# A change to a kernel

A Trainium2 kernel in raw Bass. Each change is traced through the code before it is run; then its result is given, and at the end why.

## The inputs

The reference program's inputs, by name, type and shape:

~~~text
x: float32 [64, 64, 16, 16]
L0_conv_gamma1: float32 [64]
L0_conv_beta1: float32 [64]
L0_conv_w1: float32 [64, 64, 3, 3]
L0_conv_gamma2: float32 [64]
L0_conv_beta2: float32 [64]
L0_conv_w2: float32 [64, 64, 3, 3]
L0_conv_pat: int32 [3, 3]
L0_ffn_router_w: float32 [8, 64]
L0_ffn_w1: float32 [8, 682, 64]
L0_ffn_w2: float32 [8, 64, 682]
L0_ffn_w3: float32 [8, 682, 64]
~~~

## The kernel

This version passes the check below. Parts that the changes do not touch are left out, as marked.

~~~python
from contextlib import ExitStack
import concourse.bass as bass
from concourse import mybir
ALU = mybir.AluOpType
ACT = mybir.ActivationFunctionType
AX = mybir.AxisListType
F32 = mybir.dt.float32
F32R = mybir.dt.float32r
BF16 = mybir.dt.bfloat16
I32 = mybir.dt.int32
ROUND = 1.5 * 2.0 ** 23
LEVELS = 15.0
NOT_CHOSEN = -1e30
def conv_moe_kernel(nc, x, gamma1, beta1, w1, gamma2, beta2, w2, pat, router_w, ew1, ew2, ew3, out):
    N, C, H, W = x.shape
    E, HID, _ = ew1.shape
    HW = H * W
    HALF = N // 2
    S = 512
    IMG = S // HW
    NS = HALF * HW // S
    G = S // 128
    GH = 2 * G
    NP = NS // 2
    GP = 2 * GH
    TOK = N * HW
    TAPS = 9
    ROW = C + 4
    T = 512
    TH = T // 2
    REG = TOK + T
    DUMMY = E * REG
    SNAPS = tuple(range(4, NS + 1))
    FULL = [(2 * TOK * n // NS - E * (T - 1)) // T // 4 * 4 for n in SNAPS]
    ROWS_AHEAD, ROWS_PER_TILE = 100, 4.5
    RING = 16
    NF = FULL[-1]
    HALVES_NEEDED = (2 * TOK - NF * T) // TH + E - 1
    NH = ((2 * TOK - NF * T) // TH + E - 1 + 1) // 2 * 2
    NT = NF + NH // 2
    MAP_HALVES = NF - 4
    HT = HID // 128
    HR = HID - HT * 128
    KT = HT + 1
    WST = KT * 128
    LV = len(SNAPS)
# ... lines 47 to 50 left out
    xs = nc.dram_tensor("expert_rows", [E * REG + TH, ROW], F32).ap()
    yout = nc.dram_tensor("result_rows", [2 * TOK, C], F32).ap()
    wsc = nc.dram_tensor("expert_w13", [E * 128, WST], F32).ap()
    w2sc = nc.dram_tensor("expert_w2", [E * 128, KT * C], F32).ap()
    with ExitStack() as ctx:
        def sb(name, shape, dt=F32):
            return ctx.enter_context(nc.sbuf_tensor(name, shape, dt))
        def sem(name):
            return ctx.enter_context(nc.semaphore(name))
        bank = [ctx.enter_context(nc.psum_tensor(f"bank{i}", [128, 512], F32)) for i in range(8)]
# ... lines 61 to 65 left out
        before = sb("before", [128, 128], BF16)
# ... lines 67 to 78 left out
        rows_all = yb[:, :].rearrange("p (s g r) -> p s g r", s=NS, g=GH)
        cb = sb("conv1_all", [128, NS * S])
        gb = sb("gamma_beta", [128, 4])
        bn = sb("bn_stats", [128, 2, NS, 6])
        mv = sb("bn_mean_var", [128, 2, 2])
        mv2 = sb("bn_moments", [128, 2, 2])
# ... lines 85 to 94 left out
        wblk = sb("conv_w_blocks", [128, 2, TAPS, 128], BF16)
        qt = [sb(f"quant_tmp{u}", [128, S]) for u in range(2)]
        qpad = [sb(f"quant_padded{u}", [128, IMG, H + 2, W + 2], BF16) for u in range(2)]
        sq = sb("squares", [128, 2, S])
        wide = sb("rstd_wide", [128, GP, C])
        st = sb("stats", [128, 4, GP])
        x1 = [sb(f"x1_{u}", [128, S]) for u in range(2)]
        slot_f = sb("slot_f", [128, 2, GP])
        slot_all = sb("slot_all", [128, NS, 2 * GH], I32)
        token = sb("token_no", [128, GP])
        rw = sb("router_rows", [E, C])
        rwm = sb("router_mean", [E, 1])
        rwc = sb("router_centred", [E, 2, C])
        rwt = sb("router_T", [128, 2 * E])
        lg = sb("logits", [128, GP, E])
        top2 = sb("second_minus_first", [128, GP])
        gsum = sb("gate_sum", [128, 2, GP])
        ra = sb("route_a", [128, GP, E])
        rb = sb("route_b", [128, GP, E])
        rk = sb("route_slots", [128, 2, GP, E])
        m1 = sb("route_max", [128, GP])
        mm = sb("route_pref", [128, GP])
        oh = sb("one_hot", [128, 2, GP, E])
        chosen = sb("chosen", [128, GP + 1, E], BF16)
        pos = sb("positions", [128, GP + 1, E])
        base = sb("base", [128, E])
        bases = sb("base_by_stripe", [128, NS, E])
        counts = bases[:, SNAPS[0] - 1:NS, :]
        tm = sb("tile_map_work", [128, 8, LV, E])
        run = sb("tile_map_sums", [128, 2, 2 * LV * E])
# ... lines 125 to 139 left out
        free = [0]
        def carve(*shape):
            n = 1
            for d in shape:
                n *= d
            v = cb[:, free[0]:free[0] + n]
            free[0] += n
            assert free[0] <= NS * S
            if len(shape) == 1:
                return v
            names = "abc"[:len(shape)]
            return v.rearrange(f"p ({' '.join(names)}) -> p {' '.join(names)}",
                               **{names[i]: shape[i] for i in range(1, len(shape))})
# ... lines 153 to 191 left out
        wb_rdy = sem("conv_w_blocks_ready")
        agg_rdy = sem("moments_ready")
        pr_rdy = sem("moments_paired")
        bsd_rdy = sem("bn_sd_ready")
        bva_rdy = sem("bn_var_ready")
        aff_rdy = sem("affine_ready")
        y_cen = sem("centred_copied")
        st_rdy = sem("norm_stats_ready")
        q_rdy = sem("quant_affine_ready")
        qp_rdy = sem("quant_padded_ready")
        cv_rdy = sem("conv_ready")
        c1_rdy = sem("conv1_copied")
        x1_rdy = sem("x1_ready")
        x1_kept = sem("x1_kept")
        rT_rdy = sem("rows_turned")
        lg_rdy = sem("logits_ready")
        rn_rdy = sem("rows_normed")
        rs_rdy = sem("row_squares_ready")
        rsd_rdy = sem("row_sd_ready")
# ... lines 211 to 222 left out
        w_out = sem("w_out")
        ex_rdy = sem("exp_ready")
        ex_go = sem("exp_go")
        dummy_out = sem("dummy_out")
        map_rdy = sem("map_cols_ready")
# ... lines 228 to 251 left out
        def wait_apart(eng, sem_, value):
            eng.wait_ge(sem_, value)
            eng.sem_inc(passed, 1)
        def stripe(t, s):
            return t[:, bass.ds(s * S, S)]
        def pipelined(eng, front, back, n):
            def two(i):
                for u in range(2):
                    front(i + u + 2, u)
                    back(i + u, u)
            front(0, 0)
            front(1, 1)
            two(0)
            with eng.Fori(1, n // 2 - 1) as turn:
                two(2 * turn)
            back(n - 2, 0)
            back(n - 1, 1)
        def pairs(eng, step):
            step(0, first=True)
            with eng.Fori(1, NP - 2) as p:
                step(p)
            step(NP - 2, last=2)
            step(NP - 1, last=1)
        def tiles(eng, tile):
            for v in range(4):
# ... lines 277 to 288 left out
            tile(NT - 3, 1, (1, 1, 1))
            tile(NT - 2, 2, (1, 1, 1), last=2)
            tile(NT - 1, 3, (1, 1, 1), last=1)
        conv_ps = [bank[0], bank[1]]
        w_bf = [bank[6 + k][:, 128:512].bitcast(BF16)[:, 0:TAPS * C] for k in range(2)]
        h1_ps, h3_ps, y_ps = bank[0:3], bank[3:6], bank[6]
        turn_ps = bank[7]
        def w_bank(b):
            return bank[6 + b % 2]
        cen_ps, bc_ps, var_ps = [bank[0:2], bank[2:4]], bank[4:6], bank[6:8]
        wmt_ps, wma_ps = bank[5][0:2, 0:C], bank[5][0:C, C:C + 2]
        sqs = [sq[:, :, :], cb[:, 0:2 * S].rearrange("p (u n) -> p u n", u=2)]
        rT_ps, lg_ps, pos_ps = bank[2:4], bank[4][:, 0:GP * E], bank[5][:, 0:(GP + 1) * E]
        fin_ps = [bank[0:2], bank[2:4]]
        NSMALL = 2 + 1 + 1
        block = ctx.enter_context(nc.Block())
        @block.sync
        def _(sp):
            for p in range(NP):
                if p >= 2:
                    sp.wait_ge(x_in[p % 2], 32 * (p // 2))
                for h in range(2):
                    sp.dma_start(xb[64 * h:64 * h + 64, 2 * S * p:2 * S * (p + 1)]
                                 .rearrange("c (i p) -> c i p", i=2 * IMG), xv[h, p]).then_inc(x_in[p % 2], 16)
                if p == 1:
                    for k, w in enumerate((w1, w2)):
# ... lines 315 to 325 left out
            def weights_in(e):
                for k, w in enumerate((ew1, ew3)):
                    we = w.rearrange("e h c -> e (h c)")
                    sp.dma_start(wr[:, :, k, :],
                                 we[bass.ds(e, 1), 0:HT * 128 * C].rearrange("a (p t c) -> (a p) t c", p=128, t=HT)
                                 ).then_inc(w_in, 16)
                    for h in range(2):
                        sp.dma_start(wt[TAIL3 * k:TAIL3 * k + HR, h, :],
                                     we[bass.ds(e, 1), HT * 128 * C:HID * C].rearrange("a (p n) -> (a p) n", p=HR)
                                     ).then_inc(w_in, 16)
            def weights2_in(e):
                sp.dma_start(wr2[:], ew2[bass.ds(e, 1), :, :].rearrange("a c h -> (a c) h")).then_inc(w2_in, 16)
            def weights_out(e):
                sp.dma_start(wsc[bass.ds(e * 128, 128), :], wstk[:]).then_inc(w_out, 16)
                sp.dma_start(w2sc[bass.ds(e * 128, 128), :], w2s[:].rearrange("p k c -> p (k c)")).then_inc(w_out, 16)
            weights_in(0)
            weights2_in(0)
# ... lines 343 to 354 left out
            def scattered(stripes):
                for u in range(2):
                    sp.wait_ge(scat[u], 16 * 2 * GH * ((stripes + 1 - u) // 2))
            def load_rows(j, u, two=0):
                sp.wait_ge(split_rdy, j + 1)
                n = T >> two
                for i in range(1 + two):
                    at = tmap[0:1, two, bass.ds(2 * j - 2 * NF + i if two else j, 1)]
                    src = sp.value_load(at, min_val=0, max_val=DUMMY if two else DUMMY - T)
                    sp.dma_start(xrow[u][:, 2 * i:2 * i + n // 128, :],
                                 xs[bass.ds(src, n), :].rearrange("(p g) c -> p g c", g=n // 128)
                                 ).then_inc(xr_in[i][u], 16)
            def load_weights(j, u, two=0, first=False):
                for i in range(1 + two):
                    at = tmap[0:1, 2 + two, bass.ds(2 * j - 2 * NF + i if two else j, 1)]
                    exp = sp.value_load(at, min_val=0, max_val=(E - 1) * 128)
                    if not first and i == 0:
                        sp.wait_ge(h3_rdy, KT * j - KT)
                    sp.dma_start(wbuf[i][u], wsc[bass.ds(exp, 128), :]).then_inc(wt_in[i][u], 16)
                    if not first and i == 0:
                        sp.wait_ge(w2_rdy, KT // 2 * j - KT // 2 + 2)
                    sp.dma_start(w2buf[i][u].rearrange("p k c -> p (k c)"), w2sc[bass.ds(exp, 128), :]
                                 ).then_inc(w2t_in[i][u], 16)
            def pad(e):
                end = sp.value_load(ends[0:1, e:e + 1], min_val=0, max_val=DUMMY - TH)
                sp.dma_start(xs[bass.ds(end, TH), :].rearrange("(p g) c -> p g c", g=2), pad_rows[:]).then_inc(pad_out, 16)
            scattered(SNAPS[0])
            load_rows(0, 0)
# ... lines 383 to 402 left out
            for v in range(4):
                sp.wait_ge(y_out[v], 64 * (NT // 4) - (32 if v == 3 else 0))
            for p in range(NP):
                for k in range(2):
# ... lines 407 to 409 left out
            for p in range(NP):
                sp.wait_ge(o_rdy, 2 * p + 6)
                for h in range(2):
                    sp.dma_start(outv[h, p], xb[64 * h:64 * h + 64, 2 * S * p:2 * S * (p + 1)]
                                 .rearrange("c (i p) -> c i p", i=2 * IMG)).then_inc(o_out, 16)
            sp.wait_ge(o_out, 32 * NP)
        @block.gpsimd
        def _(pool):
            def made(ins, n=[0]):
                n[0] += 1
                ins.then_inc(p_step, 1)
                pool.wait_ge(p_step, n[0])
# ... lines 422 to 442 left out
            def residual(s):
                pool.wait_ge(y_rdy, s + 2)
                nc.gpsimd.dma_start(stripe(xb, s), stripe(yb, s), accum_op=ALU.add).then_inc(x_res, 16)
# ... lines 446 to 453 left out
            def scatter_row(i):
                s, k, g = i // (2 * GH), i % (2 * GH) // GH, i % GH
                u = s % 2
                if i % (2 * GH) == 0:
                    wait_apart(pool, slot_rdy, s + 1)
                    if s >= 2:
                        wait_apart(pool, scat[u], (s - u) * 128)
                nc.gpsimd.indirect_dma_start(
                    xs, bass.IndirectOffsetOnAxis(ap=slot_all[:, s, k * GH + g:k * GH + g + 1], axis=0),
                    rows_all[:, s, g, :], None).then_inc(scat[u], 16)
            def scatter_y(j, v):
                wait_apart(pool, yr_sb, j + 3)
                if j >= 4:
                    wait_apart(pool, y_out[v], 64 * (j // 4))
                for g in range(4 if j < NT - 1 else 2):
                    nc.gpsimd.indirect_dma_start(
                        yout, bass.IndirectOffsetOnAxis(ap=dest_all[:, j, g:g + 1], axis=0),
                        yrow[j % RING][:, g, :], None, bounds_check=2 * TOK - 1, oob_is_err=False
                    ).then_inc(y_out[v], 16)
# ... lines 473 to 481 left out
        def _(act):
# ... lines 483 to 487 left out
            def square(p):
                v = p % 2
                for u in range(2):
                    s = 2 * p + u
                    act.wait_ge(cen_rdy, s + 1)
                    if u == 0:
                        act.wait_ge(var_rdy, p)
                    nc.scalar.activation(sqs[v][:, u, :], cen_ps[v][u][:], ACT.Square).then_inc(sq_rdy, 1)
                    nc.scalar.activation(stripe(yb, s), cen_ps[v][u][:], ACT.Copy).then_inc(y_cen, 1)
            def sd(p):
                act.wait_ge(sd_rdy, 2 * p + 1)
                nc.scalar.activation(st[:, 1, :], st[:, 0, :], ACT.Sqrt).then_inc(sd_rdy, 1)
# ... lines 500 to 520 left out
            def blocks(k):
                act.wait_ge(wT_rdy, k + 1)
                turned = w_bf[k].rearrange("p (t c) -> p t c", t=TAPS)
                nc.scalar.activation(wblk[0:64, k, :, 0:64], turned[0:64], ACT.Copy)
                nc.scalar.activation(wblk[64:128, k, :, 64:128], turned[64:128], ACT.Copy).then_inc(wb_rdy, 1)
            square(0)
            square(1)
# ... lines 528 to 536 left out
            def affine(l, s, u):
                act.wait_ge(qp_rdy, s + l * NS + 1)
                nc.scalar.activation(qt[u][:], stripe(cb if l else yb, s), ACT.Relu,
                                     bias=aff[:, l, 1:2], scale=aff[:, l, 0:1]).then_inc(q_rdy, 1)
            def keep_conv1(s, u):
                act.wait_ge(cv_rdy, s + 3)
                nc.scalar.activation(stripe(cb, s), conv_ps[u][:], ACT.Copy).then_inc(c1_rdy, 1)
            act.wait_ge(bva_rdy, 1)
            nc.scalar.activation(bt[:, 0, 1:2], bt[:, 0, 0:1], ACT.Sqrt).then_inc(bsd_rdy, 1)
            act.wait_ge(aff_rdy, 1)
            pipelined(act, lambda s, u: affine(0, s, u), keep_conv1, NS)
            act.wait_ge(bva_rdy, 2)
            nc.scalar.activation(bt[:, 1, 1:2], bt[:, 1, 0:1], ACT.Sqrt).then_inc(bsd_rdy, 1)
            act.wait_ge(aff_rdy, 2)
            def load_table(f):
                k = (ACT.Sqrt, ACT.Exp, ACT.Silu).index(f)
                nc.scalar.activation(table_first[:, k:k + 1], half_col[:, 0:1], f)
            def keep_x1(p):
                for u in range(2):
                    s = 2 * p + u
                    act.wait_ge(x1_rdy, s + 3)
                    nc.scalar.activation(stripe(xb, s), x1[u][:], ACT.Copy).then_inc(x1_kept, 1)
            def squares(p):
                for u in range(2):
                    act.wait_ge(rT_rdy, 2 * p + u + 1)
                    nc.scalar.activation(sq[:, u, :], rT_ps[u][:], ACT.Square).then_inc(rs_rdy, 1)
            def exps(p):
                act.wait_ge(ex_go, p + 1)
                nc.scalar.activation(lg[:], lg[:], ACT.Exp)
                nc.scalar.activation(top2[:], top2[:], ACT.Exp).then_inc(ex_rdy, 1)
            def route(p, first=False, last=0):
                act.wait_ge(rsd_rdy, 2 * p + 1)
                nc.scalar.activation(st[:, 1, :], st[:, 0, :], ACT.Sqrt).then_inc(rsd_rdy, 1)
                load_table(ACT.Exp)
                if not last:
                    for u in range(2):
                        affine(1, 2 * p + 4 + u, u)
                if not first:
                    wait_apart(act, w_out, 32 * p)
                for b in range(2):
                    n = min(512, WST - 512 * b)
                    act.wait_ge(wt_ps, 3 * p + b + 1)
                    nc.scalar.activation(wstk[:, 512 * b:512 * b + n], w_bank(b)[:, 0:n],
                                         ACT.Copy).then_inc(wt_sb, 1)
                act.wait_ge(wt_ps, 3 * p + 3)
                nc.scalar.activation(w2s[:, 0:HT, :].rearrange("p k c -> p (k c)"), w_bank(2)[:, 0:HT * C],
                                     ACT.Copy)
                nc.scalar.activation(w2s[0:HR, HT, :], w_bank(2)[0:HR, HT * C:KT * C],
                                     ACT.Copy).then_inc(wt_sb, 1)
                if first:
                    exps(p)
                if last != 1:
                    keep_x1(p + 1)
                if not first:
                    exps(p)
                if last != 1:
                    squares(p + 1)
                    load_table(ACT.Sqrt)
            for s in range(4):
                affine(1, s, s % 2)
            keep_x1(0)
            squares(0)
            pairs(act, route)
            load_table(ACT.Silu)
            def silu(j, k):
                act.wait_ge(h1_rdy, KT * j + k + 1)
                if k < HT:
                    nc.scalar.activation(sbuf[k % 3], h1_ps[k % 3][:], ACT.Silu).then_inc(silu_rdy, 1)
                    return
                nc.scalar.activation(sbuf[k % 3][0:HR, 0:TH], h1_ps[k % 3][0:HR, 0:TH], ACT.Silu)
                act.wait_ge(h3_rdy, KT * j + k + 1)
                nc.scalar.activation(sbuf[k % 3][0:HR, TH:T], h3_ps[k % 3][0:HR, TH:T], ACT.Silu).then_inc(silu_rdy, 1)
            def copy_xT(j, u):
                act.wait_ge(xt_rdy, j + 1)
                for h in range(2):
                    for t in range(2):
                        ins = nc.scalar.activation(xT[u][C * h:C * h + C, TH * t:TH * t + TH],
                                                   turn_ps[C * t:C * t + C, 0:TH], ACT.Copy)
                ins.then_inc(xt_sb, 1)
            def copy_y(j, u):
                act.wait_ge(w2_rdy, KT // 2 * j + KT // 2 + 2)
                act.wait_ge(xt_rdy, j + 1)
                nc.scalar.activation(ysb[u], y_ps[:, 0:TH], ACT.Copy).then_inc(y_sb, 1)
            def tile(j, v, two, first=False, last=0):
                u = v % 2
                if not first:
                    copy_y(j - 1, 1 - u)
                for k in range(KT):
                    silu(j, k)
                if last != 1:
                    copy_xT(j + 1, 1 - u)
# ... lines 628 to 631 left out
        def _(dve):
            class Chain:
                base = 0
                def begin(self, n=0, per=0):
                    self.at, self.k, self.per = n, 0, per
                    return self
                def __call__(self, ins, *between):
                    self.k += 1
                    ins.then_inc(self.sem, 1)
                    for work in between:
                        work()
                    dve.wait_ge(self.sem, self.base + self.at * self.per + self.k)
                def end(self):
                    assert self.k == self.per, self.k
            def chain(name):
                c = Chain()
                c.sem = sem(name)
                return c
            V = nc.vector
# ... lines 651 to 674 left out
            one(V.tensor_copy(base[:], region[:, 0, :]))
            V.tensor_copy(token[:], token0[:]).then_inc(const_v, 1)
            dve.wait_ge(th_rdy, 1)
            V.tensor_reduce(wmax[:], wc[:], AX.X, ALU.max, apply_absolute_value=True).then_inc(wm_rdy, 1)
            one(V.tensor_reduce(rwm[:], rw[:], AX.X, ALU.add))
            one(V.tensor_scalar(rwm[:], rwm[:], -1.0 / C, None, ALU.mult))
            V.tensor_scalar(rwc[:, 0, :], rw[:], rwm[:, 0:1], None, ALU.add)
            V.tensor_scalar(rwc[:, 1, :], rw[:], rwm[:, 0:1], None, ALU.add).then_inc(rr_rdy, 1)
            dve.wait_ge(wmt_rdy, 1)
            one(V.tensor_reduce(wmax_row[:], wmt_ps, AX.X, ALU.max))
            V.tensor_copy(wmax_spread[:], wmax_row[:].broadcast_to([2, C])).then_inc(wmr_rdy, 1)
            def rstd(c, *between):
                var, sd_, r, w = (st[:, k] for k in range(4))
                fill = [(f,) for f in between] + [()] * (3 - len(between))
                c(V.reciprocal(r, sd_), *fill[0])
                c(V.scalar_tensor_tensor(w, var, -0.5, r, ALU.mult, ALU.mult), *fill[1])
                c(V.tensor_tensor(w, w, r, ALU.mult), *fill[2])
                c(V.scalar_tensor_tensor(r, w, 1.5, r, ALU.add, ALU.mult))
            ln = chain("vector_layernorm")
            def variance(p):
                dve.wait_ge(var_rdy, p + 2)
                V.tensor_scalar(st[:, 0, :], var_ps[p % 2][:, 0:GP], 1e-6, None, ALU.add).then_inc(sd_rdy, 1)
            def spread(p):
                c = ln.begin(p, 4)
                dve.wait_ge(sd_rdy, 2 * p + 2)
                rstd(c)
                dve.wait_ge(bc_rdy, 2 * p + 2)
                V.tensor_copy(wide[:], st[:, 2, :].unsqueeze(2).broadcast_to([128, GP, C])).then_inc(rstd_rdy, 1)
                c.end()
            def norm(p, u):
                s = 2 * p + u
                dve.wait_ge(bc_rdy, s + 3)
                dve.wait_ge(y_cen, s + 1)
                V.tensor_tensor(stripe(yb, s), stripe(yb, s), bc_ps[u][:], ALU.mult).then_inc(y_rdy, 1)
            def stats0(p):
                for u in range(2):
                    s = 2 * p + u
                    dve.wait_ge(y_rdy, s + 2)
                    V.bn_stats(bn[:, 0, s, :], stripe(yb, s)).then_inc(st_rdy, 1)
# ... lines 714 to 726 left out
            stats0(NP - 1)
            dve.wait_ge(st_rdy, NS)
            V.memset(hbuf[HT], 0.0)
            dve.wait_ge(zero_p, 1)
# ... lines 731 to 746 left out
                one(V.reciprocal(t[:, 2:3], t[:, 1:2]))
                one(V.scalar_tensor_tensor(t[:, 3:4], t[:, 0:1], -0.5, t[:, 2:3], ALU.mult, ALU.mult))
                one(V.tensor_tensor(t[:, 3:4], t[:, 3:4], t[:, 2:3], ALU.mult))
                one(V.scalar_tensor_tensor(t[:, 2:3], t[:, 3:4], 1.5, t[:, 2:3], ALU.add, ALU.mult))
                one(V.tensor_scalar(t[:, 2:3], t[:, 2:3], gb[:, 2 * l:2 * l + 1], LEVELS * of, ALU.mult, ALU.mult))
                V.tensor_copy(aff[:, l, 0:1], t[:, 2:3])
                one(V.tensor_tensor(t[:, 3:4], mean, t[:, 2:3], ALU.mult))
                V.scalar_tensor_tensor(aff[:, l, 1:2], gb[:, 2 * l + 1:2 * l + 2], LEVELS, t[:, 3:4],
                                       ALU.mult, ALU.subtract).then_inc(aff_rdy, 1)
            q_chain = chain("vector_quant")
            def quant_round(l, s, u):
                dve.wait_ge(q_rdy, s + l * NS + 1)
                V.tensor_scalar(qt[u][:], qt[u][:], LEVELS, ROUND, ALU.min, ALU.add).then_inc(q_chain.sem, 1)
            def quant_pad(l, s, u):
                dve.wait_ge(q_chain.sem, s + l * NS + 1)
                dve.wait_ge(cv_rdy, s + l * NS + 1)
                V.tensor_scalar(qpad[u][:, :, 1:H + 1, 1:W + 1],
                                qt[u][:].rearrange("p (i a b) -> p i a b", i=IMG, a=H), -ROUND, None,
                                ALU.add).then_inc(qp_rdy, 1)
            def quantise(l, s, u):
                quant_round(l, s, u)
                quant_pad(l, s, u)
            b_chain = chain("vector_conv1_stats")
            def stats1(s, u):
                dve.wait_ge(c1_rdy, s + 3)
                c = b_chain.begin(s, 1)
                c(V.bn_stats(bn[:, 1, bass.ds(s, 1), :].rearrange("p a n -> p (a n)"), stripe(cb, s)))
                c.end()
            dve.wait_ge(gb_in, 16 * 8)
            batch_norm(0, 1.0)
            pipelined(dve, lambda s, u: quantise(0, s, u), stats1, NS)
            batch_norm(1, 1.0 / (LEVELS * LEVELS))
            r_chain = chain("vector_route")
            def add_conv(p, u):
                s = 2 * p + u
                dve.wait_ge(cv_rdy, s + NS + 3)
                dve.wait_ge(x_res, 16 * NS)
                dve.wait_ge(x1_kept, s + 1)
                dve.wait_ge(lg_rdy, p + 1)
                V.scalar_tensor_tensor(x1[u][:], conv_ps[u][:], 1.0 / (LEVELS * LEVELS), stripe(xb, s),
                                       ALU.mult, ALU.add).then_inc(x1_rdy, 1)
            def of_pair(t, p):
                v = t[:, bass.ds(2 * p, 2)]
                return v.rearrange("p a g e -> p (a g) e") if len(t.shape) == 4 else v.rearrange("p a g -> p (a g)")
            def gates(p, c, rows_p):
                total, below = gsum[:, 0], gsum[:, 1]
                first_gate, change = rows_p[:, :, C + 2], rows_p[:, :, C + 3]
                dve.wait_ge(ex_rdy, p + 1)
                c(V.tensor_reduce(total, lg[:], AX.X, ALU.add))
                c(V.scalar_tensor_tensor(below, total, 1e-9, top2[:], ALU.mult, ALU.add))
                c(V.tensor_scalar(below, below, 1.0, None, ALU.add))
                c(V.reciprocal(first_gate, below))
                V.scalar_tensor_tensor(change, top2[:], -1.0, first_gate, ALU.add, ALU.mult)
            def route(p, first=False, last=0):
                c = r_chain.begin(p, 24)
                wideof = lambda a, n: a.unsqueeze(2).broadcast_to([128, a.shape[1], n])
                rows_p = of_pair(rows_all, p)
                lgs, m2 = lg[:], top2[:]
                def norm_rows(u):
                    def work():
                        rows_s = rows_all[:, bass.ds(2 * p + u, 1)].rearrange("p a g r -> p (a g) r")
                        ins = V.tensor_tensor(rows_s[:, :, 0:C], rT_ps[u][:].rearrange("p (g c) -> p g c", c=C),
                                              wideof(st[:, 2, GH * u:GH * u + GH], C), ALU.mult)
                        if u == 1:
                            ins.then_inc(rn_rdy, 1)
                    return work
                later = lambda f: () if first else (f,)
                next_conv = [lambda u=u: add_conv(p + 1, u) if last != 1 else None for u in range(2)]
                quant = [lambda f=f, u=u: f(1, 2 * p + 4 + u, u) if not last else None
                         for f in (quant_round, quant_pad) for u in range(2)]
                dve.wait_ge(rs_rdy, 2 * p + 2)
                c(V.tensor_reduce(st[:, 0], sq[:].rearrange("p u (g c) -> p (u g) c", c=C), AX.X, ALU.add))
                V.tensor_scalar(st[:, 0], st[:, 0], 1.0 / C, 1e-5, ALU.mult, ALU.add).then_inc(rsd_rdy, 1)
                dve.wait_ge(rsd_rdy, 2 * p + 2)
                rstd(c)
                dve.wait_ge(lg_rdy, p + 2)
                c(V.tensor_tensor(ra[:], lg_ps.rearrange("p (g e) -> p g e", e=E), wideof(st[:, 2], E), ALU.mult),
                  *later(norm_rows(0)))
                c(V.tensor_reduce(m1[:], ra[:], AX.X, ALU.max), *later(norm_rows(1)))
                c(V.tensor_tensor(lgs, ra[:], wideof(m1[:], E), ALU.subtract),
                  lambda: V.tensor_copy(rows_p[:, :, C], token[:]))
                c(V.scalar_tensor_tensor(rb[:], lgs, 0.0, first_pref[:], ALU.is_equal, ALU.mult), *later(next_conv[0]))
                c(V.tensor_reduce(mm[:], rb[:], AX.X, ALU.max), *later(next_conv[1]))
                c(V.tensor_tensor(oh[:, 0], rb[:], wideof(mm[:], E), ALU.is_equal),
                  lambda: V.tensor_copy(rows_p[:, :, C + 1], mm[:]))
                c(V.scalar_tensor_tensor(ra[:], oh[:, 0], NOT_CHOSEN, lgs, ALU.mult, ALU.add), *later(quant[0]))
                c(V.tensor_reduce(m2, ra[:], AX.X, ALU.max), *later(quant[1]))
                c(V.tensor_tensor(rb[:], ra[:], wideof(m2, E), ALU.is_equal),
                  lambda: V.tensor_scalar(token[:], token[:], float(4 * S), None, ALU.add).then_inc(ex_go, 1))
                c(V.tensor_tensor(rb[:], rb[:], first_pref[:], ALU.mult))
                c(V.tensor_reduce(mm[:], rb[:], AX.X, ALU.max))
                c(V.tensor_tensor(oh[:, 1], rb[:], wideof(mm[:], E), ALU.is_equal))
                V.tensor_tensor(chosen[:, 0:GP, :], oh[:, 0], oh[:, 1], ALU.add).then_inc(ch_rdy, 1)
                if first:
                    norm_rows(0)()
                    norm_rows(1)()
                else:
                    quant[2]()
                    quant[3]()
                gates(p, c, rows_p)
                dve.wait_ge(pos_rdy, p + 1)
                c(V.tensor_tensor(pos[:], pos_ps.rearrange("p (g e) -> p g e", e=E),
                                  base[:].unsqueeze(1).broadcast_to([128, GP + 1, E]), ALU.add))
                c(V.tensor_tensor(rk[:], oh[:], pos[:, 0:GP, :].unsqueeze(1).broadcast_to([128, 2, GP, E]), ALU.mult),
                  lambda: V.tensor_copy(base[:], pos[:, GP, :]),
                  lambda: V.tensor_copy(bases[:, bass.ds(2 * p, 2)], pos[:, GH:GP + 1:GH, :]))
                c(V.tensor_reduce(slot_f[:], rk[:], AX.X, ALU.add))
                V.tensor_copy(slot_all[:, bass.ds(2 * p, 2)].rearrange("p i (k g) -> p k i g", k=2),
                              slot_f[:].rearrange("p k (i g) -> p k i g", i=2)).then_inc(slot_rdy, 2)
                if first:
                    next_conv[0]()
                    next_conv[1]()
                    for q in quant:
                        q()
                c.end()
# ... lines 862 to 868 left out
            tiles_of, begin, cnt, a, in_, tmp = (tm[:, k] for k in range(6))
            flat = lambda v: v.rearrange("p l e -> p (l e)")
            cum = tm[:, 6]
            one(V.tensor_tensor(cnt, counts, region[:], ALU.subtract))
            V.tensor_copy(ends[:], base[0:1, :]).then_inc(ends_rdy, 1)
            one(V.tensor_scalar(tmp, cnt, -(T / 2 - 0.5), 1.0 / T, ALU.add, ALU.mult))
            one(V.tensor_scalar(cum, tmp, ROUND, -ROUND, ALU.add, ALU.add))
            V.memset(begin[:, 0, :], 0.0)
            one(V.tensor_copy(begin[:, 1:LV, :], cum[:, 0:LV - 1, :]))
            one(V.tensor_tensor(tiles_of, cum, begin, ALU.subtract))
            Z = LV * E
            def less_before(out_, of):
                n = of.shape[1]
                one(V.tensor_copy(run[:, 0, Z:Z + n], of))
                step, at = 1, 0
                while step < n:
                    one(V.tensor_tensor(run[:, 1 - at, Z:Z + n], run[:, at, Z:Z + n],
                                        run[:, at, Z - step:Z - step + n], ALU.add))
                    step, at = 2 * step, 1 - at
                one(V.tensor_tensor(out_, of, run[:, at, Z:Z + n], ALU.subtract))
            less_before(flat(tmp), flat(tiles_of))
            def place(a_, in_t, less_, n_of, start, rows_, reg, exps, col):
                one(V.tensor_scalar(a_, less_, tile_no[:, 0:1], None, ALU.add))
                one(V.tensor_tensor(in_t, a_, n_of, ALU.is_lt))
                one(V.scalar_tensor_tensor(in_t, a_, 0.0, in_t, ALU.is_ge, ALU.mult))
                one(V.scalar_tensor_tensor(a_, a_, float(rows_), start, ALU.mult, ALU.add))
                one(V.tensor_tensor(a_, a_, reg, ALU.add))
                one(V.tensor_tensor(a_, a_, in_t, ALU.mult))
                one(V.tensor_reduce(tcol[:, col:col + 1], a_, AX.X, ALU.add))
                if col:
                    one(V.tensor_reduce(tcol[:, 4:5], in_t, AX.X, ALU.add))
                one(V.tensor_tensor(in_t, in_t, exps, ALU.mult))
                one(V.tensor_reduce(tcol[:, 2 + col:3 + col], in_t, AX.X, ALU.add))
# ... lines 902 to 907 left out
            V.tensor_copy(tmap[:, 0, :], bank[5][0:1, 0:128])
            V.tensor_scalar(tmap[:, 2, :], bank[5][0:1, 128:256], 128.0, None, ALU.mult).then_inc(tmap_rdy, 1)
            rest, first, nh, ah, inh, less = (th[:, k] for k in range(6))
            def half_counts():
                one(V.tensor_scalar(a, tmp, float(NF), 0.0, ALU.add, ALU.max))
                one(V.tensor_tensor(a, a, tiles_of, ALU.min))
                one(V.tensor_reduce(first, a.rearrange("p l e -> p e l"), AX.X, ALU.add))
                one(V.tensor_scalar(first, first, float(T), None, ALU.mult))
                one(V.tensor_tensor(rest, cnt[:, LV - 1, :], first, ALU.subtract))
                one(V.tensor_scalar(nh, rest, TH / 2 - 0.5, 1.0 / TH, ALU.add, ALU.mult))
                one(V.tensor_scalar(nh, nh, ROUND, -ROUND, ALU.add, ALU.add))
            def half_columns():
                one(V.tensor_scalar(tcol[:, 4:5], tcol[:, 4:5], -float(DUMMY), float(DUMMY), ALU.mult, ALU.add))
                V.tensor_tensor(tcol[:, 1:2], tcol[:, 1:2], tcol[:, 4:5], ALU.add)
                V.tensor_copy(twide[:, 1, :], tcol[:, 3:4].broadcast_to([128, 128])).then_inc(map_rdy, 1)
            def half_rows():
                dve.wait_ge(mapT_rdy, 2)
                V.tensor_scalar(expert_of[:, 1, :], y_ps[:, 384:512], -1.0, float(E), ALU.mult, ALU.add)
                V.tensor_copy(tmap[:, 1, :], y_ps[0:1, 256:384])
                V.tensor_scalar(tmap[:, 3, :], y_ps[0:1, 384:512], 128.0, None, ALU.mult).then_inc(tmap_rdy, 1)
            d_chain = chain("vector_split")
            def split(j, u, two=0):
# ... lines 930 to 948 left out
            def hidden(j, k):
                dve.wait_ge(silu_rdy, KT * j + k + 1)
                dve.wait_ge(h3_rdy, KT * j + k + 1)
                dve.wait_ge(w2_rdy, KT // 2 * j + k // 2)
                if k < HT:
                    V.tensor_tensor(hbuf[k], sbuf[k % 3], h3_ps[k % 3][:], ALU.mult).then_inc(mul_rdy, 1)
                    return
                for i, ps in enumerate((h1_ps, h3_ps)):
                    rows_ = slice(TH * i, TH * i + TH)
                    ins = V.tensor_tensor(hbuf[k][0:HR, rows_], sbuf[k % 3][0:HR, rows_],
                                          ps[k % 3][TAIL3:TAIL3 + HR, rows_], ALU.mult)
                ins.then_inc(mul_rdy, 1)
            def rows_out(j, v, r):
                if j + 2 < NT:
                    dve.wait_ge(xt_sb, j + 3)
                else:
                    dve.wait_ge(xt_rdy, j + 3)
                if j >= RING:
                    dve.wait_ge(y_out[v], 16 * (j - v - RING + 4))
                V.tensor_tensor(yrow[r].rearrange("p (t q) c -> p q t c", t=2),
                                turn_ps[:, TH:T].rearrange("p (q t c) -> p q t c", q=2, t=2),
                                gate_of_row[v].rearrange("p (t q) -> p q t", t=2).unsqueeze(3)
                                .broadcast_to([128, 2, 2, C]), ALU.mult).then_inc(yr_sb, 1)
# ... lines 972 to 993 left out
            def add(p):
                for u in range(2):
                    s = 2 * p + u
                    dve.wait_ge(fin_rdy, s + 9)
                    V.tensor_tensor(stripe(xb, s), stripe(xb, s), fin_ps[p % 2][u][:], ALU.add).then_inc(o_rdy, 1)
# ... lines 999 to 1005 left out
        def _(pe):
# ... lines 1007 to 1014 left out
            def centred(p):
                for u in range(2):
                    s = 2 * p + u
                    pe.wait_ge(x_in[p % 2], (p // 2) * 32 + 32)
                    if p >= 2:
                        pe.wait_ge(y_cen, s - 3)
                    mm(cen_ps[p % 2][u][:], centre[:], stripe(xb, s), start=True, stop=True).then_inc(cen_rdy, 1)
            def var(p):
                pe.wait_ge(sq_rdy, 2 * p + 2)
                for g in range(2 * G):
                    ins = mm(var_ps[p % 2][:, 2 * g:2 * g + 2],
                             sqs[p % 2].rearrange("p u n -> p (u n)")[:, 128 * g:128 * g + 128], half_col[:],
                             start=True, stop=True)
                ins.then_inc(var_rdy, 1)
            def spread(p):
                pe.wait_ge(rstd_rdy, p + 1)
                for u in range(2):
                    if p >= 1:
                        pe.wait_ge(y_rdy, 2 * p + u)
                    for g in range(G):
                        ins = nc.tensor.transpose(bc_ps[u][:, 128 * g:128 * g + 128],
                                                  wide[:].rearrange("p g c -> p (g c)")[:, S * u + 128 * g:S * u + 128 * g + 128],
                                                  ident[:])
                    ins.then_inc(bc_rdy, 1)
# ... lines 1039 to 1045 left out
            def turn_conv_weights(k):
                pe.wait_ge(wq_rdy, k + 5)
                for t in range(TAPS):
                    ins = nc.tensor.transpose(w_bf[k][:, C * t:C * t + C],
                                              wdup[:, k, t, :, :].rearrange("o d i -> o (d i)"), ident_bf[0:C, 0:C])
                ins.then_inc(wT_rdy, 1)
# ... lines 1052 to 1062 left out
            def pair_up(l):
                pe.wait_ge(agg_rdy, l + 1)
                mm(bank[6][:, 0:2], pair[:], mv2[:, l, :], start=True, stop=True).then_inc(pr_rdy, 1)
            def conv(l, s, u):
                pe.wait_ge(qp_rdy, s + l * NS + 3)
                if l == 0:
                    pe.wait_ge(c1_rdy, s + 1)
                else:
                    pe.wait_ge(x1_rdy, s + 1)
                for t in range(TAPS):
                    ky, kx = divmod(t, 3)
                    ins = mm(conv_ps[u][:], wblk[:, l, t, :], qpad[u][:, :, ky:ky + H, kx:kx + W],
                             start=t == 0, stop=t == TAPS - 1)
                ins.then_inc(cv_rdy, 1)
            pair_up(0)
            pipelined(pe, lambda s, u: conv(0, s, u), lambda s, u: None, NS)
            pair_up(1)
            pe.wait_ge(rwt_rdy, 1)
            def turn_rows(p):
                pe.wait_ge(rn_rdy, p + 1)
                for u in range(2):
                    pe.wait_ge(x1_rdy, 2 * p + u + 3)
                    for g in range(G):
                        ins = mm(rT_ps[u][:, 128 * g:128 * g + 128], x1[u][:, 128 * g:128 * g + 128],
                                 centre[:], start=True, stop=True)
                    ins.then_inc(rT_rdy, 1)
            def logits(p):
                for u in range(2):
                    for g in range(G):
                        ins = mm(lg_ps[:, 16 * (G * u + g):16 * (G * u + g) + 16], x1[u][:, 128 * g:128 * g + 128],
                                 rwt[:], start=True, stop=True)
                ins.then_inc(lg_rdy, 1)
            def conv_pair(p):
                for u in range(2):
                    conv(1, 2 * p + u, u)
# ... lines 1098 to 1114 left out
            def positions(p):
                pe.wait_ge(ch_rdy, p + 2)
                mm(pos_ps, before[:], chosen[:].rearrange("p g e -> p (g e)"), start=True, stop=False)
                for g in range(GP):
                    n = GP - g
                    ins = mm(pos_ps[:, E * (g + 1):E * (GP + 1)].rearrange("p (g e) -> p g e", e=E), ones_bf[:],
                             chosen[:, g, :].unsqueeze(1).broadcast_to([128, n, E]), start=False, stop=g == GP - 1)
                ins.then_inc(pos_rdy, 1)
            def route(p, first=False, last=0):
                stack_weights(p)
                if first:
                    positions(p)
                if last != 1:
                    turn_rows(p + 1)
                if not first:
                    positions(p)
                if last != 1:
                    logits(p + 1)
                if not last:
                    conv_pair(p + 2)
# ... lines 1135 to 1139 left out
            def turn_map(i, row_ps, wide_ps):
                pe.wait_ge(map_rdy, i + 1)
                mm(row_ps, tcol[:, i:i + 1], ident[:], start=True, stop=True)
                mm(wide_ps, twide[:, i, :], ident[:], start=True, stop=True).then_inc(mapT_rdy, 1)
            turn_map(0, bank[5][0:1, 0:128], bank[5][:, 128:256])
            def turn(j, u):
                pe.wait_ge(split_rdy, j + 3)
                for q in range(2):
                    ins = nc.tensor.transpose(turn_ps[:, 128 * q:128 * q + 128], pairs_x[u][:, q, :], ident[:])
                return ins
            def rows_out(j, u):
                pe.wait_ge(y_sb, j + 2)
                pe.wait_ge(yr_sb, j + 2)
                for q in range(2):
                    ins = nc.tensor.transpose(turn_ps[:, TH + 128 * q:TH + 128 * q + 128],
                                              ysb[u][:, 128 * q:128 * q + 128], ident[:])
                return ins
# ... lines 1157 to 1173 left out
            def down(j, u, k, two=0):
                if k == 0:
                    pe.wait_ge(w2t_in[0][u], (j - u) * 8 + 16)
                    if two:
                        pe.wait_ge(w2t_in[1][u], (j - NF - u) * 8 + 16)
                    pe.wait_ge(y_sb, j + 1)
                wait_apart(pe, mul_rdy, KT * j + k + 5)
                for i in range(k, k + 2):
                    for e in range(2):
                        ins = mm(y_ps[C * e:C * e + C, 0:TH], w2buf[e * two][u][:, i, :],
                                 hbuf[i][:, TH * e:TH * e + TH], start=i == 0, stop=i == KT - 1)
                ins.then_inc(w2_rdy, 1)
            def tile(j, v, two, first=False, last=0):
                u = v % 2
                for k in range(KT):
# ... lines 1189 to 1210 left out
_INS = ['x', 'L0_conv_gamma1', 'L0_conv_beta1', 'L0_conv_w1', 'L0_conv_gamma2', 'L0_conv_beta2', 'L0_conv_w2',
        'L0_conv_pat', 'L0_ffn_router_w', 'L0_ffn_w1', 'L0_ffn_w2', 'L0_ffn_w3']
def kernel(**inputs):
# ... lines 1214 to 1219 left out
    for name in _INS:
        a = np.ascontiguousarray(inputs[name])
        arrays[f"in_{name}"] = a
        args.append(nc.dram_tensor(f"in_{name}", a.shape, mb.dt.from_np(a.dtype), kind="ExternalInput").ap())
    shape = inputs['x'].shape
    args.append(nc.dram_tensor("out_0", shape, mb.dt.from_np(np.dtype("float32")), kind="ExternalOutput").ap())
# ... lines 1226 to 1229 left out
~~~

## The check

Each version is built for the chip and then run in the instruction-level simulator with its race detector on. The run must end, and the outputs must be finite and agree with the reference within bounds. A version can fail by a data race, a semaphore race, a deadlock, NaN or inf, wrong values, a read of memory that it has not written, or a refusal by the build. The simulator fills memory that was never written with NaN and refuses most reads of bytes that still belong to an earlier tile.

## Change 1, to the kernel above

~~~diff
--- before.py
+++ after.py
@@ -198,6 +198,7 @@
         y_cen = sem("centred_copied")
         st_rdy = sem("norm_stats_ready")
         q_rdy = sem("quant_affine_ready")
+        round_rdy = sem("quant_rounded")
         qp_rdy = sem("quant_padded_ready")
         cv_rdy = sem("conv_ready")
         c1_rdy = sem("conv1_copied")
@@ -300,6 +301,9 @@
         sqs = [sq[:, :, :], cb[:, 0:2 * S].rearrange("p (u n) -> p u n", u=2)]
         rT_ps, lg_ps, pos_ps = bank[2:4], bank[4][:, 0:GP * E], bank[5][:, 0:(GP + 1) * E]
         fin_ps = [bank[0:2], bank[2:4]]
+        def of_pair(t, p):
+            v = t[:, bass.ds(2 * p, 2)]
+            return v.rearrange("p a g e -> p (a g) e") if len(t.shape) == 4 else v.rearrange("p a g -> p (a g)")
         NSMALL = 2 + 1 + 1
         block = ctx.enter_context(nc.Block())
         @block.sync
@@ -560,10 +564,21 @@
                 for u in range(2):
                     act.wait_ge(rT_rdy, 2 * p + u + 1)
                     nc.scalar.activation(sq[:, u, :], rT_ps[u][:], ACT.Square).then_inc(rs_rdy, 1)
+            def pads(p):
+                for u in range(2):
+                    s = 2 * p + u
+                    act.wait_ge(round_rdy, s + NS + 1)
+                    act.wait_ge(cv_rdy, s + NS + 1)
+                    nc.scalar.activation(qpad[u][:, :, 1:H + 1, 1:W + 1],
+                                         qt[u][:].rearrange("p (i a b) -> p i a b", i=IMG, a=H),
+                                         ACT.Copy, bias=-ROUND).then_inc(qp_rdy, 1)
+            def tokens(p):
+                nc.scalar.activation(of_pair(rows_all, p)[:, :, C], token[:], ACT.Copy)
             def exps(p):
                 act.wait_ge(ex_go, p + 1)
                 nc.scalar.activation(lg[:], lg[:], ACT.Exp)
                 nc.scalar.activation(top2[:], top2[:], ACT.Exp).then_inc(ex_rdy, 1)
+                nc.scalar.activation(token[:], token[:], ACT.Copy, bias=float(4 * S))
             def route(p, first=False, last=0):
                 act.wait_ge(rsd_rdy, 2 * p + 1)
                 nc.scalar.activation(st[:, 1, :], st[:, 0, :], ACT.Sqrt).then_inc(rsd_rdy, 1)
@@ -583,12 +598,15 @@
                                      ACT.Copy)
                 nc.scalar.activation(w2s[0:HR, HT, :], w_bank(2)[0:HR, HT * C:KT * C],
                                      ACT.Copy).then_inc(wt_sb, 1)
+                tokens(p)
                 if first:
                     exps(p)
                 if last != 1:
                     keep_x1(p + 1)
                 if not first:
                     exps(p)
+                if not last:
+                    pads(p + 2)
                 if last != 1:
                     squares(p + 1)
                     load_table(ACT.Sqrt)
@@ -753,7 +771,8 @@
                 one(V.tensor_tensor(t[:, 3:4], mean, t[:, 2:3], ALU.mult))
                 V.scalar_tensor_tensor(aff[:, l, 1:2], gb[:, 2 * l + 1:2 * l + 2], LEVELS, t[:, 3:4],
                                        ALU.mult, ALU.subtract).then_inc(aff_rdy, 1)
-            q_chain = chain("vector_quant")
+            q_chain = Chain()
+            q_chain.sem = round_rdy
             def quant_round(l, s, u):
                 dve.wait_ge(q_rdy, s + l * NS + 1)
                 V.tensor_scalar(qt[u][:], qt[u][:], LEVELS, ROUND, ALU.min, ALU.add).then_inc(q_chain.sem, 1)
@@ -785,9 +804,6 @@
                 dve.wait_ge(lg_rdy, p + 1)
                 V.scalar_tensor_tensor(x1[u][:], conv_ps[u][:], 1.0 / (LEVELS * LEVELS), stripe(xb, s),
                                        ALU.mult, ALU.add).then_inc(x1_rdy, 1)
-            def of_pair(t, p):
-                v = t[:, bass.ds(2 * p, 2)]
-                return v.rearrange("p a g e -> p (a g) e") if len(t.shape) == 4 else v.rearrange("p a g -> p (a g)")
             def gates(p, c, rows_p):
                 total, below = gsum[:, 0], gsum[:, 1]
                 first_gate, change = rows_p[:, :, C + 2], rows_p[:, :, C + 3]
@@ -812,8 +828,7 @@
                     return work
                 later = lambda f: () if first else (f,)
                 next_conv = [lambda u=u: add_conv(p + 1, u) if last != 1 else None for u in range(2)]
-                quant = [lambda f=f, u=u: f(1, 2 * p + 4 + u, u) if not last else None
-                         for f in (quant_round, quant_pad) for u in range(2)]
+                quant = [lambda u=u: quant_round(1, 2 * p + 4 + u, u) if not last else None for u in range(2)]
                 dve.wait_ge(rs_rdy, 2 * p + 2)
                 c(V.tensor_reduce(st[:, 0], sq[:].rearrange("p u (g c) -> p (u g) c", c=C), AX.X, ALU.add))
                 V.tensor_scalar(st[:, 0], st[:, 0], 1.0 / C, 1e-5, ALU.mult, ALU.add).then_inc(rsd_rdy, 1)
@@ -824,7 +839,7 @@
                   *later(norm_rows(0)))
                 c(V.tensor_reduce(m1[:], ra[:], AX.X, ALU.max), *later(norm_rows(1)))
                 c(V.tensor_tensor(lgs, ra[:], wideof(m1[:], E), ALU.subtract),
-                  lambda: V.tensor_copy(rows_p[:, :, C], token[:]))
+                  )
                 c(V.scalar_tensor_tensor(rb[:], lgs, 0.0, first_pref[:], ALU.is_equal, ALU.mult), *later(next_conv[0]))
                 c(V.tensor_reduce(mm[:], rb[:], AX.X, ALU.max), *later(next_conv[1]))
                 c(V.tensor_tensor(oh[:, 0], rb[:], wideof(mm[:], E), ALU.is_equal),
@@ -832,7 +847,7 @@
                 c(V.scalar_tensor_tensor(ra[:], oh[:, 0], NOT_CHOSEN, lgs, ALU.mult, ALU.add), *later(quant[0]))
                 c(V.tensor_reduce(m2, ra[:], AX.X, ALU.max), *later(quant[1]))
                 c(V.tensor_tensor(rb[:], ra[:], wideof(m2, E), ALU.is_equal),
-                  lambda: V.tensor_scalar(token[:], token[:], float(4 * S), None, ALU.add).then_inc(ex_go, 1))
+                  lambda: dve.sem_inc(ex_go, 1))
                 c(V.tensor_tensor(rb[:], rb[:], first_pref[:], ALU.mult))
                 c(V.tensor_reduce(mm[:], rb[:], AX.X, ALU.max))
                 c(V.tensor_tensor(oh[:, 1], rb[:], wideof(mm[:], E), ALU.is_equal))
@@ -840,9 +855,6 @@
                 if first:
                     norm_rows(0)()
                     norm_rows(1)()
-                else:
-                    quant[2]()
-                    quant[3]()
                 gates(p, c, rows_p)
                 dve.wait_ge(pos_rdy, p + 1)
                 c(V.tensor_tensor(pos[:], pos_ps.rearrange("p (g e) -> p g e", e=E),
~~~

### Trace

1. The diff, hunk by hunk.
   - A new semaphore `round_rdy`.
   - `of_pair` moves from the Vector block to the outer scope.
   - ACT gains `pads(p)`: it reads `qt[u]`, writes the interior of `qpad[u]`, increments `qp_rdy`, and waits on `round_rdy` and `cv_rdy`.
   - ACT gains `tokens(p)`: it reads `token` and writes column C of `rows_all`.
   - `exps` gains an in-place add of `4 * S` on `token`.
   - ACT `route` calls `tokens(p)` after the weight copies and `pads(p + 2)` after the exps.
   - `q_chain.sem` becomes `round_rdy`.
   - The Vector `quant` list shrinks from four entries to two, rounds only.
   - The Vector copy of `token` into `rows_p` goes.
   - The Vector add on `token`, which carried `.then_inc(ex_go, 1)`, becomes `dve.sem_inc(ex_go, 1)`.
   - The `else: quant[2](); quant[3]()` goes.

2. Names and operands. `of_pair` uses only its arguments and `bass`, so ACT can call it. `of_pair(rows_all, p)[:, :, C]` has shape [128, GP], and so does `token`. The `pads` input is a contiguous view [128, IMG, H, W], and the output is the same shape inside the padded tile, in SBUF. `ACT.Copy` takes an immediate bias. The Trainium skill says ACTIVATE applies scale and bias as one fp32 fused multiply-add, so subtracting ROUND from a rounded value is exact, and levels 0 to 15 fit bf16. No fault in the operands.

3. Counts of `round_rdy`. `quant_round(l, s, u)` increments once per stripe, NS for layer 0 and then layer 1. After the round of stripe s of layer 1 the value is s + NS + 1, which is what `pads` waits for. In route p the rounds are for 2p+4 and 2p+5, and `pads(p + 2)` handles s = 2p+4 and 2p+5. For p = 0: stripes 4 and 5, values NS+5 and NS+6. For the last two routes neither engine has work, since both tests are `not last`. The calls for the first four layer-1 stripes on the Vector engine are in lines left out; `quantise` still includes the pad. The counts match.

4. Does `qp_rdy`, now incremented by two engines, race? `conv` waits s + l*NS + 3, so there is an offset of 2. ACT issues `affine(1, 5, 1)` in route 0 before `pads(2)`. Its wait is `qp_rdy` at 5 + NS + 1 = NS+6, which needs the pads through stripe 3, all the Vector engine's pads. Each ACT increment therefore follows the last Vector increment. Closed by `act.wait_ge(qp_rdy, s + l * NS + 1)`.

5. WAR on `qt` and `qpad`. For a middle trip p = 2, `affine(1, 8, 0)` waits `qp_rdy` at NS+9, pads through stripe 6, issued by ACT in route 1. So `qt[0]` is free. The pad of stripe 8 waits `cv_rdy` at NS+9, which with its offset of 2 means conv 6 is finished, the last reader of `qpad[0]`. Both hold.

6. Can the new waits deadlock? In route 0 the Vector rounds stand at the end, behind `gates` (needs `ex_rdy` 1) and `pos_rdy`. ACT gives `ex_rdy` in `exps(0)`, before `keep_x1(1)` and `pads(2)`. The Vector engine runs `next_conv` and the rounds without waiting for the pads. In later routes the rounds come before `ex_go`. The PE's `conv_pair(p + 2)` stands after `logits(p + 1)`, so `squares(p + 1)` gets its rows. No cycle is visible; the body of `stack_weights` is left out.

7. `token` on ACT. The first value is from `V.tensor_copy(token[:], token0[:])`; ACT's wait on `rsd_rdy` in route 0 follows a much later Vector instruction, on a FIFO engine. Does `tokens(p + 1)` read after the write in `exps(p)`, given that a same-engine read after write is not safe by itself? `squares(p + 1)` is issued on ACT after that write and increments `rs_rdy`; the Vector engine waits `rs_rdy`, reduces, and increments `rsd_rdy`; ACT route p+1 begins with `act.wait_ge(rsd_rdy, ...)`. That round trip orders it even for p = NP-3, where the next route has no affine. The read in `tokens(p)` followed by the write in `exps(p)` is a WAR on one engine, and no wait between them covers the read.

8. Column C of `rows_all` and the scatter on Pool. `tokens(p)` comes before the Exp that increments `ex_rdy`; `gates` waits `ex_rdy` p+1, and `slot_rdy` is incremented after it. The scatter waits `slot_rdy`. Columns 0:C, C+1, C+2 and C+3 written by the Vector engine do not share bytes with column C. Ordered.

9. `ex_go`. The old form attached the increment to a Vector engine instruction issued after the `rb` comparison. The new form is:
   `c(V.tensor_tensor(rb[:], ra[:], wideof(m2, E), ALU.is_equal), lambda: dve.sem_inc(ex_go, 1))`.
   `Chain.__call__` does `ins.then_inc(self.sem, 1)`, then `work()`, then `dve.wait_ge(...)`. So the order on the queue is: comparison, bare increment, then the wait for the comparison. The comparison reads `m2`, and `lgs, m2 = lg[:], top2[:]`, so it reads `top2`. What does ACT do after `act.wait_ge(ex_go, p + 1)`? It runs Exp on `lg` in place, and then `nc.scalar.activation(top2[:], top2[:], ACT.Exp)`, which writes `top2`.

10. Is the comparison finished when `ex_go` rises? The Trainium skill's PSUM page says that semaphore operations run on the sequencer, which only waits for earlier instructions to be dispatched, and that an increment on a trailing sequencer instruction is no completion signal. The last completion awaited before it is the chain wait of `V.tensor_reduce(m2, ...)`. That covers the write of `top2` and every earlier reader of `lg` (the `ra` update was waited for too), but not the comparison. For p = 0, `ex_go` can be 1 with the comparison in flight, and ACT goes on to Exp of `lg` and of `top2`. Does another ACT wait cover it? In route 0, `exps(0)` directly follows `tokens(0)`. In later routes `keep_x1(p + 1)` waits for `x1_rdy` of `add_conv`, issued before the comparison. Nothing else orders them. The Exp of `lg` in front usually gives the comparison time, but time is not an order.

11. Other readers. `lg` is safe, as step 10 shows. `gates` reads `top2` after `ex_rdy`. Only the comparison's read of `top2` against ACT's write is open; if it lost, the second choice would also be wrong.

12. Weighing. The moved pads, the counts and the read after write on `token` close. The bare `sem_inc` leaves a Vector read of `top2` and a Scalar write of `top2` unordered from the first route on. Values would likely survive in most timings, but a race detector judges by ordering. The forecast is a data race on `top2`; the residual doubt is whether the simulator treats the bare increment as following the comparison's completion.

Verdict before the run: it fails with a data race (chance of passing: 20 in 100).

### Result

The version failed with a data race.

~~~text
RaceCondition: Single-core race (core 0)
WRITE(second_minus_first) without proper synchronization with prior op READ(second_minus_first) which is DVE instruction #214, but this WRITE is only synchronized with DVE instructions through #213.
Prior Instruction I-6001 : DVE TensorTensor wait:S[vector_route]>=13 out=[dt.float32@route_b_set:[[128, 128], [1, 128]]] in=[dt.float32@route_a_set:[[128, 128], [1, 128]], dt.float32@second_minus_first_set:[[16, 128], [1, 16], [0, 8]]] op=AluOpType.is_equal  update:S[vector_route]++1
Current Instruction I-4741 : ACT Activation out=[dt.float32@second_minus_first_set:[[16, 128], [1, 16]]] in=[dt.float32@second_minus_first_set:[[16, 128], [1, 16]], 0, 1, 0] func=ActivationFunctionType.Exp  update:S[exp_ready]++1
~~~

## Trying a fix

Step 10 of the trace found this fault. READ(second_minus_first), DVE #214, is the `is_equal` comparison in route 0, whose wait of `vector_route` >= 13 makes it the chain's 14th. The WRITE is `exps`' Exp of `top2`, covered only through #213. The bare `dve.sem_inc(ex_go, 1)` must follow the chain's wait for 14.

~~~diff
--- before.py
+++ after.py
@@ -847,6 +847,6 @@
                 c(V.scalar_tensor_tensor(ra[:], oh[:, 0], NOT_CHOSEN, lgs, ALU.mult, ALU.add), *later(quant[0]))
                 c(V.tensor_reduce(m2, ra[:], AX.X, ALU.max), *later(quant[1]))
-                c(V.tensor_tensor(rb[:], ra[:], wideof(m2, E), ALU.is_equal),
-                  lambda: dve.sem_inc(ex_go, 1))
+                c(V.tensor_tensor(rb[:], ra[:], wideof(m2, E), ALU.is_equal))
+                dve.sem_inc(ex_go, 1)
                 c(V.tensor_tensor(rb[:], rb[:], first_pref[:], ALU.mult))
                 c(V.tensor_reduce(mm[:], rb[:], AX.X, ALU.max))
~~~

`c(...)` now waits for the comparison's own increment before the bare `sem_inc` on `ex_go`, so both Exps follow the read of `top2`. The counts stay: 24 chain steps a route and one `ex_go`. ACT starts `exps` slightly later, but the comparison waits on nothing from ACT, so no cycle arises. The residual risk is a second fault in the moved pads or token path, which the first race stopped the run from reaching; steps 3 to 8 hold when recounted. Chance of passing: 83 in 100.

The patched version passed the check.

The run confirms that the reordered `sem_inc` passes the check; the patched version was not run on a chip. The patch cures the fault and gives up only releasing ACT with the comparison in flight. "must follow the chain's wait" is too strong: `ex_go` on a later Vector instruction, as before the change, would do. "waits on nothing from ACT" is false: `rs_rdy` stands ahead. "steps 3 to 8 hold" rests partly on left-out lines.

## Why change 1 failed

The rule comes from the Trainium skill's PSUM page: a sequencer increment waits only until earlier engine instructions are dispatched, not until they complete. Before the change, `ex_go` was attached to the `token` add issued after the comparison, so on a strict FIFO engine its completion covered the comparison.

By the skill's rule the order is missing on a chip too. Exp of `lg` runs first and may give the comparison time; whether values would be damaged was not run.

The trace in hindsight. The forecast was right, by the right cause: step 10, prepared by step 9.

Step 6's "runs `next_conv` and the rounds without waiting for the pads" holds for route 0, of which it speaks, but not for later routes. In route 1 the round of stripe 6 waits `q_rdy` NS+7. Its `affine(1, 6, 0)` waits `qp_rdy` NS+7, which is ACT's pad of stripe 4 from route 0. Only the same route's pads are not awaited, and the patched version ran to its end.

Step 10 is false for the last route in "In later routes `keep_x1(p + 1)` waits": with `last=1` that call is skipped.

The first result settles step 12's doubt about how the checker treats a bare increment, and the patched version shows that one after the chain's wait is accepted. Steps 3 and 6 rested partly on left-out lines; "Values would likely survive" in step 12 is a guess. No second fault showed.

To carry over. When an increment moves from an engine instruction to a bare `sem_inc`, find the last completion actually awaited before it, and check every operand that the released engine reads or overwrites against instructions issued after that point.
